# A change to a kernel

A Trainium2 kernel in raw Bass. Each change is traced through the code before it is run; then its result is given, and at the end why.

## The inputs

The reference program's inputs, by name, type and shape:

~~~text
x: float32 [64, 128, 256]
adj: float32 [64, 128, 128]
nodemask: float32 [64, 128]
L0_gnn_Wqk: float32 [256, 512]
L0_gnn_Wv: float32 [256, 256]
L1_gnn_W1: float32 [512, 256]
L1_gnn_b1: float32 [512]
L1_gnn_gamma: float32 [512]
L1_gnn_beta: float32 [512]
L1_gnn_W2: float32 [256, 512]
L1_gnn_b2: float32 [256]
~~~

## The kernel

This version passes the check below. Parts that the changes do not touch are left out, as marked.

~~~python
from contextlib import ExitStack
import concourse.bass as bass
from concourse import mybir
ALU = mybir.AluOpType
ACT = mybir.ActivationFunctionType
F32 = mybir.dt.float32
F32R = mybir.dt.float32r
BF16 = mybir.dt.bfloat16
AX_X = mybir.AxisListType.X
P = 128
EPS = 1e-5
class Group:
    def __init__(self, it, k):
        self.n = it * 2 + k
        self.half = it + k // 2
        self.par = k % 2
def wait(eng, sem, value):
    if isinstance(value, int) and value <= 0:
        return
    eng.wait_ge(sem, value)
def plain(eng, sem):
    eng.wait_ge(sem, 1)
def build_program(nc, x, adj, nodemask, Wqk, Wv, W1, b1, gamma, beta, W2, b2, out):
    B, N, D = x.shape
    DH = W1.shape[0]
    GR = 4
    NG = B // GR
    DC = D // P
    HC = DH // P
    GN = GR * N
    W2N = D + 2
    ALL = (0, 1, 2, 3)
    HALVES = ((0, 1), (2, 3))
    assert N == P and DC == 2 and HC == 4 and GN == 512 and NG % 2 == 0
    with ExitStack() as ctx:
        def sb(name, shape, dt=F32):
            return ctx.enter_context(nc.sbuf_tensor(name, shape, dt))
        def sem(name):
            return ctx.enter_context(nc.semaphore(name))
# ... lines 40 to 124 left out
        ps = ctx.enter_context(nc.psum_tensor("ps", [P, 8, 512], F32))
# ... lines 126 to 134 left out
        LAST_BANK = (0, 1, 2, 3)
        ps_c2 = ps[:, 6:8, :].rearrange("p a (b d) -> p (a b) d", d=D)
        s = {name: sem(name) for name in """
            wqk_loaded wv_loaded w1_loaded vec_loaded w2_loaded b2_loaded ident_zero ident_ready ones_ready consts_ready wqk_tr wqk_copied m_done vec_tr w1_tr w2_tr
            m_hi_ready m_lo_ready wv_hi_ready wv_lo_ready w1_hi_ready w1_lo_ready w2_hi_ready w2_lo_ready
            vec_ready beta_ready w2t_ready w2g_ready w2mean_done w2beta_done w2c_ready cbeta_ready
            xt_done ht_done t_done s_done pt_done v_done wt_done pcol_done g_done z_done w1_done w2_done qt_done c2_done
            xt_ready xt_hi_ready xt_lo_ready tt_ready am_ready w_ready wrow_ready wmax_ready wbias_ready e_ready
            einv_ready prow_ready pcol_ready
            hn_ready ht_ready cnt_ready cnt1_ready be_ready he_ready deg_ready deg1_ready dinv_ready dn_ready pn_ready
            rr_ready gp_ready gp_hi_ready gp_lo_ready r1_ready st1_ready mv1_ready ve1_ready rstd1_ready x1_ready
            zt_hi_ready zt_lo_ready h_ready h_hi_ready h_lo0_ready h_lo_ready sq_ready q1_ready q_ready ssq_ready
            hmu2_ready hvar_ready hve_ready rs_ready u0_ready u_ready u_hi_ready u_lo_ready
            base0_ready base_ready f_ready st2_ready mv2_ready ve2_ready rstd2_ready nmr_ready y_ready y2_ready
# ... lines 149 to 153 left out
        M_LOADS = 3
        block = ctx.enter_context(nc.Block())
        @block.sync
        def _(sp):
            def load(g):
                rows = bass.ds(g.n * GR, GR)
                sp.dma_start(x_in[:, g.par], x[rows].rearrange("b n d -> n b d")).then_inc(x_loaded[g.par], 16)
                sp.dma_start(a_in[:, g.par], adj[rows].rearrange("b n e -> n b e")).then_inc(a_loaded[g.par], 16)
                sp.dma_start(edge_in[:, g.par], adj[rows, 0, :].partition_broadcast(P)).then_inc(m_loaded[g.par], 16)
                sp.dma_start(mask_in[:, g.par], nodemask[rows].partition_broadcast(P)).then_inc(m_loaded[g.par], 16)
                sp.dma_start(mrow_in[:, g.par], nodemask[rows]).then_inc(m_loaded[g.par], 16)
            def load_over(old, new):
                wait(sp, s["mv1_ready"], old.n + 1)
                wait(sp, s["am_ready"], old.n + 1)
                load(new)
            def store(g):
                plain(sp, a_loaded[0])
                sp.wait_ge(s["y_ready"], g.n * GR + GR)
                sp.dma_start(out[bass.ds(g.n * GR, GR)].rearrange("b n d -> n b d"), y[:, g.par]).then_inc(
                    stored[g.par], 16)
            def store_last(g):
                for ks, written in zip(HALVES, (s["y_ready"], s["y2_ready"])):
                    sp.wait_ge(written, (g.n * GR if ks[0] == 0 else 0) + len(ks))
                    sp.dma_start(out[g.n * GR + ks[0]:g.n * GR + ks[-1] + 1].rearrange("b n d -> n b d"),
                                 y[:, g.par, ks[0]:ks[-1] + 1]).then_inc(stored[g.par], 16)
# ... lines 179 to 203 left out
        def _(pe):
            def split_product(o, w, m, first, last):
                for j, (a, b) in enumerate(((1, 0), (0, 1), (0, 0))):
                    mm = nc.tensor.matmul(o, w[a], m[b], start=first and j == 0, stop=last and j == 2)
                return mm
            def warm_up():
                pe.wait_ge(s["ident_ready"], 1)
                for i in range(12):
                    nc.tensor.transpose(ps[:, 7, (i % 4) * P:(i % 4 + 1) * P], ident[:], ident[:])
            def wqk_transposes():
                pe.wait_ge(s["wqk_loaded"], 16)
                for part in range(2):
                    for a in range(DC):
                        for c in range(DC):
                            mm = nc.tensor.transpose(ps[:, 4 + part, a * D + c * P:a * D + (c + 1) * P],
                                                     wqk_raw[:, c, part * D + a * P:part * D + (a + 1) * P], ident[:])
                    mm.then_inc(s["wqk_tr"], 1)
            def m_product():
                pe.wait_ge(s["wqk_copied"], 2)
                for c in range(DC):
                    for a in range(DC):
                        mm = nc.tensor.matmul(ps[:, 6, c * D:(c + 1) * D], wq_t[:, a, c * P:(c + 1) * P],
                                              wk_t[:, a, :], start=a == 0, stop=a == DC - 1)
                mm.then_inc(s["m_done"], 1)
            def w1_transposes():
                pe.wait_ge(s["w1_loaded"], 16)
                for c in range(DC):
                    for hc in range(HC):
                        mm = nc.tensor.transpose(ps[:, 4 + c, hc * P:(hc + 1) * P],
                                                 w1_raw[:, hc, c * P:(c + 1) * P], ident[:])
                mm.then_inc(s["w1_tr"], 1)
                pe.wait_ge(s["vec_loaded"], 16 * 3)
                nc.tensor.transpose(ps[:, 7, 0:3 * HC], vec_rows[:], ident[0:3 * HC, 0:3 * HC]).then_inc(
                    s["vec_tr"], 1)
            def w2_transposes():
                pe.wait_ge(s["w2_loaded"], 16)
                pe.wait_ge(s["vec_ready"], 1)
                for hc in range(HC):
                    for c in range(DC):
                        off = (hc % 2) * D + c * P
                        mm = nc.tensor.transpose(ps[:, 6 + hc // 2, off:off + P],
                                                 w2_raw[:, c, hc * P:(hc + 1) * P], ident[:])
                mm.then_inc(s["w2_tr"], 1)
            def w2_mean():
                pe.wait_ge(s["w1_lo_ready"], 1)
                pe.wait_ge(s["w2g_ready"], 1)
                for hc in range(HC):
                    mm = nc.tensor.matmul(ps[:, 4, 0:D], ones_mean[:], w2_g[:, hc, :], start=hc == 0,
                                          stop=hc == HC - 1)
                mm.then_inc(s["w2mean_done"], 1)
            def w2_beta():
                pe.wait_ge(s["w2t_ready"], 1)
                pe.wait_ge(s["beta_ready"], 1)
                for hc in range(HC):
                    mm = nc.tensor.matmul(ps[:, 5, 0:D], beta_rows[:, hc, :], w2_t[:, hc, :],
                                          start=hc == 0, stop=hc == HC - 1)
                mm.then_inc(s["w2beta_done"], 1)
            def transpose_inputs(m):
                pe.wait_ge(x_loaded[m.par], 16 * (m.half + 1))
                wait(pe, s["r1_ready"], m.n * GR)
                for c in range(DC):
                    for k in range(GR):
                        mm = nc.tensor.transpose(ps_xt[:, c, k * N:(k + 1) * N],
                                                 x_in[:, m.par, k, c * P:(c + 1) * P], ident[:])
                    mm.then_inc(s["xt_done"], 1)
            def transpose_incidence(m):
                pe.wait_ge(s["hn_ready"], m.n + 1)
                wait(pe, s["rr_ready"], m.n)
                wait(pe, s["ssq_ready"], m.n - 1)
                for k in range(GR):
                    mm = nc.tensor.transpose(ps_ht[:, k, :], hn[:, k, :], ident_bf[:])
                mm.then_inc(s["ht_done"], 1)
            def t_product(n):
                pe.wait_ge(s["xt_ready"], n.n * DC + DC)
                for c in range(DC):
                    pe.wait_ge(s["xt_lo_ready"], n.n * DC + c + 1)
                    for co in range(DC):
                        mm = split_product(ps_xt[:, co, :],
                                           (m_hi[:, c, co * P:(co + 1) * P], m_lo[:, c, co * P:(co + 1) * P]),
                                           (xt_hi[:, c, :], xt_lo[:, c, :]), c == 0, c == DC - 1)
                mm.then_inc(s["t_done"], 1)
            def s_product(n):
                pe.wait_ge(s["tt_ready"], n.n + 1)
                pe.wait_ge(s["xt_ready"], n.n * DC + DC)
                wait(pe, s["u0_ready"], n.n * GR - GR)
                for k in range(GR):
                    for c in range(DC):
                        mm = nc.tensor.matmul(ps_s[:, k, :], tt[:, c, k * N:(k + 1) * N], xt[:, c, k * N:(k + 1) * N],
                                              start=c == 0, stop=c == DC - 1)
                mm.then_inc(s["s_done"], 1)
            def p_transposes(n):
                pe.wait_ge(s["pn_ready"], n.n + 1)
                pe.wait_ge(s["ht_ready"], n.n + 1)
                for k in range(GR):
                    mm = nc.tensor.transpose(ps_pt[:, k, :], pn[:, k, :], ident[:])
                mm.then_inc(s["pt_done"], 1)
            def v_product(n, ks):
                for k in ks:
                    for c in range(DC):
                        mm = split_product(ps_v[:, k, :], (xt_hi[:, c, k * N:(k + 1) * N],
                                                           xt_lo[:, c, k * N:(k + 1) * N]),
                                           (wv_hi[:, c, :], wv_lo[:, c, :]), c == 0, c == DC - 1)
                    mm.then_inc(s["v_done"], 1)
            def w_transpose(n):
                pe.wait_ge(s["w_ready"], n.n * GR + GR)
                nc.tensor.transpose(ps[0:GR, 2, 0:N], w_col[:], ident[:]).then_inc(s["wt_done"], 1)
            def p_transpose(n):
                plain(pe, s["ident_ready"])
                pe.wait_ge(s["prow_ready"], n.n + 1)
                nc.tensor.transpose(ps[:, 2, N:N + GR], p_row[:], ident[0:GR, 0:GR]).then_inc(s["pcol_done"], 1)
            def g_product(n):
                pe.wait_ge(s["rr_ready"], n.n + 1)
                pe.wait_ge(s["pcol_ready"], n.n + 1)
                for k in range(GR):
                    mm = nc.tensor.matmul(ps_s[:, k, :], ht[:, k, :], rr[:, k, :], start=True, stop=True)
                mm.then_inc(s["g_done"], 1)
            def z_product(g):
                pe.wait_ge(s["gp_ready"], g.n + 1)
                wait(pe, s["u0_ready"], g.n * GR - 1)
                for k in range(GR):
                    pe.wait_ge(s["x1_ready"], g.n * GR + k + 1)
                    for c in range(DC):
                        mm = nc.tensor.matmul(ps_zt[:, c, k * N:(k + 1) * N], x1[:, g.par, k, c * P:(c + 1) * P],
                                              gp[:, g.par, k, :], start=True, stop=True)
                mm.then_inc(s["z_done"], 1)
            def w1_product(g):
                for hc in range(HC):
                    if hc == 2:
                        wait(pe, s["f_ready"], g.n * GR - GR)
                    for c in range(DC):
                        if hc == 0:
                            pe.wait_ge(s["zt_lo_ready"], g.n * DC + c + 1)
                        mm = split_product(ps[:, W1_BANK[hc], :],
                                           (w1_hi[:, c, hc * P:(hc + 1) * P], w1_lo[:, c, hc * P:(hc + 1) * P]),
                                           (zt_hi[:, c, :], zt_lo[:, c, :]), c == 0, c == DC - 1)
                    mm.then_inc(s["w1_done"], 1)
            def w2_product(g, n, k):
                if k == 2:
                    pe.wait_ge(s["u0_ready"], g.n * GR + 1)
                if k == 3:
                    pe.wait_ge(s["gp_ready"], n.n + 1)
                for hc in range(HC):
                    if k == 0:
                        pe.wait_ge(s["h_lo_ready" if hc else "h_lo0_ready"], g.n * (HC - 1) + hc if hc else g.n + 1)
                    if k == 0 and hc == HC - 1:
                        pe.wait_ge(s["h_ready"], g.n * HC + HC)
                    mm = split_product(ps[:, W2_BANK[k], 0:W2N],
                                       (h_hi[:, hc, k * N:(k + 1) * N], h_lo[:, hc, k * N:(k + 1) * N]),
                                       (w2_hi[:, hc, :], w2_lo[:, hc, :]), hc == 0, hc == HC - 1)
                mm.then_inc(s["w2_done"], 1)
            def q_transposes(g):
                pe.wait_ge(s["q_ready"], g.n + 1)
                pe.wait_ge(s["rr_ready"], g.n + 2)
                for k in range(GR):
                    mm = nc.tensor.transpose(ps_qt[:, k, :], q[:, k * N:(k + 1) * N], ident[:])
                mm.then_inc(s["qt_done"], 1)
            def q_last(g):
                pe.wait_ge(s["q_ready"], g.n + 1)
                for k in range(GR):
                    mm = nc.tensor.transpose(ps[:, 4, k * N:(k + 1) * N], q[:, k * N:(k + 1) * N], ident[:])
                mm.then_inc(s["qt_done"], 1)
            def w2_last(g):
                for hc in range(HC):
                    pe.wait_ge(s["h_lo_ready" if hc else "h_lo0_ready"], g.n * (HC - 1) + hc if hc else g.n + 1)
                    if hc == 0:
                        pe.wait_ge(s["r1_ready"], g.n * GR + GR)
                        pe.wait_ge(s["gp_ready"], g.n + 1)
                        pe.wait_ge(s["ssq_ready"], g.n)
                        pe.wait_ge(s["u0_ready"], g.n * GR)
                    for k in range(GR):
                        mm = split_product(ps[:, LAST_BANK[k], 0:W2N],
                                           (h_hi[:, hc, k * N:(k + 1) * N], h_lo[:, hc, k * N:(k + 1) * N]),
                                           (w2_hi[:, hc, :], w2_lo[:, hc, :]), hc == 0, hc == HC - 1)
                        if hc == HC - 1:
                            mm.then_inc(s["w2_done"], 1)
            def c2_product(g, h_group):
                pe.wait_ge(s["h_ready"], h_group.n * HC + HC)
                pe.wait_ge(s["gp_lo_ready"], g.n + 1)
                pe.wait_ge(s["u_lo_ready"], g.n + 1)
                for k in range(GR):
                    mm = split_product(ps_c2[:, k, :], (gp_hi[:, g.par, k, :], gp_lo[:, g.par, k, :]),
                                       (u_hi[:, k, :], u_lo[:, k, :]), True, True)
                mm.then_inc(s["c2_done"], GR)
            def c2_last(g, ks):
                for k in ks:
                    pe.wait_ge(s["u_ready"], g.n * GR + k + 1)
                    if k == 0:
                        pe.wait_ge(s["f_ready"], g.n * GR)
                    mm = nc.tensor.matmul(ps_c2[:, k, :], gp[:, g.par, k, :], u[:, k, :], start=True, stop=True)
                mm.then_inc(s["c2_done"], len(ks))
            def step(g, n, m, last):
                z_product(g)
                t_product(n)
                transpose_incidence(n)
                w1_product(g)
                s_product(n)
                p_transposes(n)
                v_product(n, (0, 1))
                w_transpose(n)
                v_product(n, (2, 3))
                if last:
                    c2_product(last, g)
                else:
                    pe.wait_ge(s["w2_lo_ready"], 1)
                p_transpose(n)
                w2_product(g, n, 0)
                g_product(n)
                w2_product(g, n, 1)
                w2_product(g, n, 2)
                if m:
                    transpose_inputs(m)
                q_transposes(g)
                w2_product(g, n, 3)
            first = Group(0, 0)
            warm_up()
            transpose_inputs(first)
            wqk_transposes()
            pe.wait_ge(s["ones_ready"], 1)
            transpose_incidence(first)
            m_product()
            w1_transposes()
            pe.wait_ge(s["m_lo_ready"], 1)
            t_product(first)
            w2_transposes()
            s_product(first)
            p_transposes(first)
            pe.wait_ge(s["wv_lo_ready"], 1)
            v_product(first, (0,))
            w_transpose(first)
            v_product(first, (1, 2, 3))
            p_transpose(first)
            g_product(first)
            w2_mean()
            transpose_inputs(Group(0, 1))
            w2_beta()
            pe.wait_ge(s["cbeta_ready"], 1)
            pe.wait_ge(s["w2c_ready"], 1)
            step(Group(0, 0), Group(0, 1), Group(0, 2), None)
            step(Group(0, 1), Group(0, 2), Group(0, 3), Group(0, 0))
            with pe.Fori(1, NG // 2 - 1) as it:
                for k in range(2):
                    step(Group(it, k), Group(it, k + 1), Group(it, k + 2), Group(it - 1, k + 1))
            step(Group(0, NG - 2), Group(0, NG - 1), None, Group(0, NG - 3))
            end = Group(0, NG - 1)
            z_product(end)
            w1_product(end)
            c2_product(Group(0, NG - 2), end)
            w2_last(end)
            q_last(end)
            for ks in HALVES:
                c2_last(end, ks)
        @block.scalar
        def _(act):
            def zt_high(g):
                act.wait_ge(s["z_done"], g.n + 1)
                for c in range(DC):
                    nc.scalar.copy(zt_hi[:, c, :], ps_zt[:, c, :]).then_inc(s["zt_hi_ready"], 1)
            def t_copy(n):
                act.wait_ge(s["t_done"], n.n + 1)
                nc.scalar.copy(tt[:], ps_xt).then_inc(s["tt_ready"], 1)
            def hidden(g, by_block=False):
                for hc in range(HC):
                    act.wait_ge(s["w1_done"], g.n * HC + hc + 1)
                    if hc == 0:
                        wait(act, s["h_lo0_ready"], g.n)
                    if hc == 1:
                        wait(act, s["h_lo_ready"], g.n * (HC - 1))
                    nc.scalar.activation(h[:, hc, :], ps[:, W1_BANK[hc], :], ACT.Relu,
                                         bias=vec_cols[:, hc:hc + 1]).then_inc(s["h_ready"], 1)
                    act.wait_ge(s["h_ready"], g.n * HC + hc + 1)
                    nc.scalar.copy(h_hi[:, hc, :], h[:, hc, :]).then_inc(s["h_hi_ready"], 1)
                    if by_block:
                        if hc == 0:
                            act.wait_ge(s["q1_ready"], g.n)
                        nc.scalar.activation(sq[:, hc, :], h[:, hc, :], ACT.Square).then_inc(s["sq_ready"], 1)
                if not by_block:
                    wait(act, s["q1_ready"], g.n)
                    nc.scalar.activation(sq[:], h[:], ACT.Square).then_inc(s["sq_ready"], HC)
            def final_norm(g, ks=ALL):
                act.wait_ge(s["nmr_ready"], g.n * GR + ks[-1] + 1)
                if ks[0] == 0:
                    wait(act, stored[g.par], 16 * g.half)
                for k in ks:
                    nc.scalar.activation(y[:, g.par, k, :], f[:, k, :], ACT.Identity, bias=nmr[:, k:k + 1],
                                         scale=rstd2[:, k:k + 1]).then_inc(s["y_ready"], 1)
            def softmax_exp(n):
                act.wait_ge(s["wbias_ready"], n.n + 1)
                nc.scalar.activation(e_row[:], w_row[:], ACT.Exp, bias=w_bias[:], scale=1.0 / 16.0,
                                     accum_out=e_sum[:]).then_inc(s["e_ready"], 1)
            def u_copy(g, ks=ALL, bank=W2_BANK):
                for k in ks:
                    act.wait_ge(s["w2_done"], g.n * GR + k + 1)
                    if k == 0:
                        wait(act, s["u_ready"], g.n * GR)
                    nc.scalar.copy(u0[:, k, :], ps[:, bank[k], 0:W2N]).then_inc(s["u0_ready"], 1)
            def u_high(g):
                act.wait_ge(s["u_ready"], g.n * GR + GR)
                wait(act, s["c2_done"], g.n * GR)
                nc.scalar.copy(u_hi[:], u[:]).then_inc(s["u_hi_ready"], 1)
            def g_copy(n):
                act.wait_ge(s["g_done"], n.n + 1)
                wait(act, s["c2_done"], n.n * GR - GR)
                nc.scalar.copy(gp[:, n.par], ps_s).then_inc(s["gp_ready"], 1)
            def g_high(n):
                act.wait_ge(s["gp_ready"], n.n + 1)
                nc.scalar.copy(gp_hi[:, n.par], gp[:, n.par]).then_inc(s["gp_hi_ready"], 1)
            def xt_copy(m, parts=("xt", "high")):
                if "xt" in parts:
                    for c in range(DC):
                        act.wait_ge(s["xt_done"], m.n * DC + c + 1)
                        nc.scalar.copy(xt[:, c, :], ps_xt[:, c, :]).then_inc(s["xt_ready"], 1)
                if "high" in parts:
                    for c in range(DC):
                        act.wait_ge(s["xt_ready"], m.n * DC + c + 1)
                        nc.scalar.copy(xt_hi[:, c, :], xt[:, c, :]).then_inc(s["xt_hi_ready"], 1)
            def step(g, n, m, last, old):
                zt_high(g)
                t_copy(n)
                if last:
                    u_high(last)
                hidden(g)
                softmax_exp(n)
                if old:
                    final_norm(old)
                u_copy(g, (0,))
                g_copy(n)
                g_high(n)
                u_copy(g, (1, 2))
                if m:
                    xt_copy(m)
                u_copy(g, (3,))
            def w2_scaled():
                act.wait_ge(s["w2_tr"], 1)
                nc.scalar.copy(w2_t, ps[:, 6:8, :].rearrange("p a (b d) -> p (a b) d", d=D)).then_inc(
                    s["w2t_ready"], 1)
                act.wait_ge(s["vec_ready"], 1)
                for hc in range(HC):
                    off = (hc % 2) * D
                    ins = nc.scalar.activation(w2_g[:, hc, :], ps[:, 6 + hc // 2, off:off + D], ACT.Copy,
                                               scale=vec_cols[:, HC + hc:HC + hc + 1])
                ins.then_inc(s["w2g_ready"], 1)
            act.dma_start(wqk_raw[:], Wqk.rearrange("(c p) a -> p c a", p=P)).then_inc(s["wqk_loaded"], 16)
            act.dma_start(wv_raw[:], Wv.rearrange("(c p) a -> p c a", p=P)).then_inc(s["wv_loaded"], 16)
            first = Group(0, 0)
            xt_copy(first, ("xt",))
            act.wait_ge(s["wqk_tr"], 1)
            nc.scalar.copy(wq_t, ps[:, 4, :].rearrange("p (a d) -> p a d", a=DC)).then_inc(s["wqk_copied"], 1)
            xt_copy(first, ("high",))
            act.wait_ge(s["m_done"], 1)
            nc.scalar.copy(m_hi[:], ps[:, 6, :].rearrange("p (a d) -> p a d", a=DC)).then_inc(s["m_hi_ready"], 1)
            act.wait_ge(s["wv_loaded"], 16)
            nc.scalar.copy(wv_hi[:], wv_raw[:]).then_inc(s["wv_hi_ready"], 1)
            act.wait_ge(s["w1_tr"], 1)
            nc.scalar.copy(w1_hi[:], ps[:, 4:6, :]).then_inc(s["w1_hi_ready"], 1)
            t_copy(first)
            w2_scaled()
            softmax_exp(first)
            g_copy(first)
            g_high(first)
            xt_copy(Group(0, 1))
            act.wait_ge(s["w2beta_done"], 1)
            nc.scalar.copy(cbeta[:], ps[:, 5, 0:D]).then_inc(s["cbeta_ready"], 1)
            act.wait_ge(s["consts_ready"], 1)
            act.wait_ge(s["w2c_ready"], 1)
            nc.scalar.copy(w2_hi[:, :, 0:D], w2_c[:]).then_inc(s["w2_hi_ready"], 1)
            step(Group(0, 0), Group(0, 1), Group(0, 2), None, None)
            step(Group(0, 1), Group(0, 2), Group(0, 3), Group(0, 0), None)
            with act.Fori(1, NG // 2 - 1) as it:
                for k in range(2):
                    step(Group(it, k), Group(it, k + 1), Group(it, k + 2), Group(it - 1, k + 1), Group(it - 1, k))
            step(Group(0, NG - 2), Group(0, NG - 1), None, Group(0, NG - 3), Group(0, NG - 4))
            end = Group(0, NG - 1)
            zt_high(end)
            u_high(Group(0, NG - 2))
            hidden(end, by_block=True)
            final_norm(Group(0, NG - 3))
            u_copy(end, ALL, LAST_BANK)
            final_norm(Group(0, NG - 2))
            final_norm(end, HALVES[0])
        @block.vector
        def _(dve):
            V = nc.vector
            def w1_low():
                dve.wait_ge(s["w1_hi_ready"], 1)
                V.tensor_tensor(w1_lo[:], ps[:, 4:6, :], w1_hi[:].bitcast(F32), ALU.subtract).then_inc(
                    s["w1_lo_ready"], 1)
            def w2_centred():
                dve.wait_ge(s["w2mean_done"], 1)
                dve.wait_ge(s["w2g_ready"], 1)
                V.tensor_tensor(w2_c[:], w2_g, ps[:, 4, 0:D].unsqueeze(1).to_broadcast([P, HC, D]),
                                ALU.subtract).then_inc(s["w2c_ready"], 1)
            def xt_low(m):
                for c in range(DC):
                    dve.wait_ge(s["xt_hi_ready"], m.n * DC + c + 1)
                    V.tensor_tensor(xt_lo[:, c, :], xt[:, c, :], xt_hi[:, c, :].bitcast(F32),
                                    ALU.subtract).then_inc(s["xt_lo_ready"], 1)
            def final_sum(g, ks=ALL):
                part = slice(ks[0], ks[-1] + 1)
                done = g.n * GR + ks[-1] + 1
                dve.wait_ge(s["c2_done"], done)
                dve.wait_ge(s["base_ready"], g.n + 1)
                if ks[0] == 0:
                    wait(dve, s["y_ready"], g.n * GR)
                V.tensor_tensor(f[:, part], ps_c2[:, part], base[:, part], ALU.add).then_inc(s["f_ready"], len(ks))
            def final_stats(g, ks=ALL):
                part = slice(ks[0], ks[-1] + 1)
                done = g.n * GR + ks[-1] + 1
                dve.wait_ge(s["f_ready"], done)
                for k in ks:
                    ins = V.bn_stats(st2[:, k, :], f[:, k, :])
                ins.then_inc(s["st2_ready"], len(ks))
                plain(dve, s["vec_ready"])
                dve.wait_ge(s["st2_ready"], done)
                for k in ks:
                    ins = V.bn_aggr(mv2[:, k, :], st2[:, k, :])
                ins.then_inc(s["mv2_ready"], len(ks))
                dve.wait_ge(s["mv2_ready"], done)
                V.tensor_scalar(ve2[:, part], mv2[:, part, 1], EPS, None, ALU.add).then_inc(s["ve2_ready"], len(ks))
            def final_bias(g, ks=ALL):
                part = slice(ks[0], ks[-1] + 1)
                dve.wait_ge(s["rstd2_ready"], g.n * GR + ks[-1] + 1)
                V.scalar_tensor_tensor(out=nmr[:, part], in0=mv2[:, part, 0], scalar=-1.0, in1=rstd2[:, part],
                                       op0=ALU.mult, op1=ALU.mult).then_inc(s["nmr_ready"], len(ks))
            def zt_low(g):
                for c in range(DC):
                    dve.wait_ge(s["zt_hi_ready"], g.n * DC + c + 1)
                    V.tensor_tensor(zt_lo[:, c, :], ps_zt[:, c, :], zt_hi[:, c, :].bitcast(F32),
                                    ALU.subtract).then_inc(s["zt_lo_ready"], 1)
            def incidence(m):
                dve.wait_ge(a_loaded[m.par], 16 * (m.half + 1))
                wait(dve, s["pn_ready"], m.n)
                wait(dve, s["ht_done"], m.n)
                V.tensor_scalar(hn[:], a_in[:, m.par], 0.0, None, ALU.not_equal).then_inc(s["hn_ready"], 1)
            def edge_sizes(n):
                dve.wait_ge(s["ht_done"], n.n + 1)
                wait(dve, s["g_done"], n.n)
                V.tensor_copy(ht[:], ps_ht).then_inc(s["ht_ready"], 1)
                dve.wait_ge(s["ht_ready"], n.n + 1)
                V.tensor_reduce(cnt[:], ht[:], AX_X, ALU.add).then_inc(s["cnt_ready"], 1)
                dve.wait_ge(s["cnt_ready"], n.n + 1)
                V.tensor_scalar(cnt1[:], cnt[:], 1.0, None, ALU.max).then_inc(s["cnt1_ready"], 1)
                dve.wait_ge(s["cnt1_ready"], n.n + 1)
                V.reciprocal(be[:], cnt1[:]).then_inc(s["be_ready"], 1)
            def degrees(n):
                dve.wait_ge(s["he_ready"], n.n + 1)
                V.tensor_reduce(deg[:], he[:], AX_X, ALU.add).then_inc(s["deg_ready"], 1)
                dve.wait_ge(s["deg_ready"], n.n + 1)
                V.scalar_tensor_tensor(out=deg1[:], in0=deg[:], scalar=0.0, in1=deg[:], op0=ALU.is_le,
                                       op1=ALU.max).then_inc(s["deg1_ready"], 1)
                dve.wait_ge(s["deg1_ready"], n.n + 1)
                V.reciprocal(deg_inv[:], deg1[:]).then_inc(s["dinv_ready"], 1)
                dve.wait_ge(s["dinv_ready"], n.n + 1)
                V.scalar_tensor_tensor(out=dn[:], in0=deg[:], scalar=0.0, in1=deg_inv[:], op0=ALU.is_gt,
                                       op1=ALU.mult).then_inc(s["dn_ready"], 1)
            def hidden_low(g, hc):
                dve.wait_ge(s["h_hi_ready"], g.n * HC + hc + 1)
                V.tensor_tensor(h_lo[:, hc, :], h[:, hc, :], h_hi[:, hc, :].bitcast(F32),
                                ALU.subtract).then_inc(s["h_lo_ready"], 1)
            def dots(n):
                dve.wait_ge(s["am_ready"], n.n + 1)
                dve.wait_ge(s["s_done"], n.n + 1)
                for k in range(GR):
                    V.tensor_tensor_reduce(dot_junk[:, k, :], ps_s[:, k, :], am[:, k, :], 1.0, 0.0, ALU.mult, ALU.add,
                                           w_col[:, k:k + 1]).then_inc(s["w_ready"], 1)
            def r_scale(n):
                dve.wait_ge(s["pt_done"], n.n + 1)
                dve.wait_ge(s["be_ready"], n.n + 1)
                V.tensor_tensor(rr[:], ps_pt, be[:].unsqueeze(2).to_broadcast([P, GR, N]),
                                ALU.mult).then_inc(s["rr_ready"], 1)
            def softmax_max(n):
                dve.wait_ge(s["wt_done"], n.n + 1)
                V.tensor_tensor(w_row[:], ps[0:GR, 2, 0:N], mrow_in[:, n.par], ALU.mult).then_inc(s["wrow_ready"], 1)
                dve.wait_ge(s["wrow_ready"], n.n + 1)
                V.tensor_reduce(w_max[:], w_row[:], AX_X, ALU.max).then_inc(s["wmax_ready"], 1)
                dve.wait_ge(s["wmax_ready"], n.n + 1)
                V.tensor_scalar(w_bias[:], w_max[:], -1.0 / 16.0, None, ALU.mult).then_inc(s["wbias_ready"], 1)
            def softmax_scale(n):
                dve.wait_ge(s["e_ready"], n.n + 1)
                V.reciprocal(e_inv[:], e_sum[:]).then_inc(s["einv_ready"], 1)
                dve.wait_ge(s["einv_ready"], n.n + 1)
                V.tensor_scalar(p_row[:], e_row[:], e_inv[:], None, ALU.mult).then_inc(s["prow_ready"], 1)
            def residual(n):
                dve.wait_ge(s["pcol_done"], n.n + 1)
                V.tensor_copy(p_col[:], ps[:, 2, N:N + GR]).then_inc(s["pcol_ready"], 1)
                dve.wait_ge(s["pcol_ready"], n.n + 1)
                for k in range(GR):
                    dve.wait_ge(s["v_done"], n.n * GR + k + 1)
                    V.scalar_tensor_tensor(out=r1[:, k, :], in0=ps_v[:, k, :], scalar=p_col[:, k:k + 1],
                                           in1=x_in[:, n.par, k, :], op0=ALU.mult,
                                           op1=ALU.add).then_inc(s["r1_ready"], 1)
            def x1_stats(n):
                for k in range(GR):
                    dve.wait_ge(s["r1_ready"], n.n * GR + k + 1)
                    V.bn_stats(st1[:, k, :], r1[:, k, :]).then_inc(s["st1_ready"], 1)
            def x1_aggregate(n):
                plain(dve, s["vec_ready"])
                dve.wait_ge(s["st1_ready"], n.n * GR + GR)
                for k in range(GR):
                    ins = V.bn_aggr(mv1[:, k, :], st1[:, k, :])
                ins.then_inc(s["mv1_ready"], 1)
                dve.wait_ge(s["mv1_ready"], n.n + 1)
                V.tensor_scalar(ve1[:], mv1[:, :, 1], EPS, None, ALU.add).then_inc(s["ve1_ready"], 1)
            def x1_apply(n):
                dve.wait_ge(s["rstd1_ready"], n.n + 1)
                wait(dve, s["base_ready"], n.n - 1)
                for k in range(GR):
                    V.tensor_scalar(x1[:, n.par, k, :], r1[:, k, :], mv1[:, k, 0:1], rstd1[:, k:k + 1],
                                    ALU.subtract, ALU.mult).then_inc(s["x1_ready"], 1)
            def square_sums(g, q_t):
                dve.wait_ge(s["qt_done"], g.n + 1)
                V.tensor_reduce(ssq[:], q_t, AX_X, ALU.add).then_inc(s["ssq_ready"], 1)
            def square_blocks(g, half):
                dve.wait_ge(s["sq_ready"], g.n * HC + 2 * half + 2)
                V.tensor_tensor(q1[:, half, :], sq[:, 2 * half, :], sq[:, 2 * half + 1, :], ALU.add).then_inc(
                    s["q1_ready"], 1)
                if half == 1:
                    dve.wait_ge(s["q1_ready"], g.n + 2)
                    V.tensor_tensor(q[:], q1[:, 0, :], q1[:, 1, :], ALU.add).then_inc(s["q_ready"], 1)
            def hidden_stats(g, ks=ALL):
                part = slice(ks[0], ks[-1] + 1)
                done = g.n * GR + ks[-1] + 1
                dve.wait_ge(s["u0_ready"], done)
                V.scalar_tensor_tensor(out=hmu2[:, part], in0=u0[:, part, D], scalar=-1.0, in1=u0[:, part, D],
                                       op0=ALU.mult, op1=ALU.mult).then_inc(s["hmu2_ready"], len(ks))
                dve.wait_ge(s["hmu2_ready"], done)
                V.scalar_tensor_tensor(out=hvar[:, part], in0=ssq[:, part], scalar=1.0 / DH, in1=hmu2[:, part],
                                       op0=ALU.mult, op1=ALU.add).then_inc(s["hvar_ready"], len(ks))
                dve.wait_ge(s["hvar_ready"], done)
                V.tensor_scalar(hve[:, part], hvar[:, part], 0.0, EPS, ALU.max, ALU.add).then_inc(
                    s["hve_ready"], len(ks))
            def u_rows(g, ks=ALL):
                dve.wait_ge(s["rs_ready"], g.n * GR + ks[-1] + 1)
                if ks[0] == 0:
                    wait(dve, s["u_lo_ready"], g.n)
                for k in ks:
                    V.scalar_tensor_tensor(out=u[:, k, :], in0=u0[:, k, 0:D], scalar=rs[:, k:k + 1], in1=cbeta[:],
                                           op0=ALU.mult, op1=ALU.add).then_inc(s["u_ready"], 1)
            def step(g, n, m, last, old):
                zt_low(g)
                if last:
                    u_rows(last)
                edge_sizes(n)
                if old:
                    final_sum(old)
                degrees(n)
                if old:
                    final_stats(old)
                for hc in range(1, HC):
                    hidden_low(g, hc)
                dots(n)
                softmax_max(n)
                r_scale(n)
                if old:
                    final_bias(old)
                softmax_scale(n)
                if m:
                    incidence(m)
                residual(n)
                x1_stats(n)
                x1_aggregate(n)
                x1_apply(n)
                if m:
                    xt_low(m)
                square_sums(g, ps_qt)
                hidden_stats(g)
            first = Group(0, 0)
            dve.wait_ge(s["wqk_tr"], 2)
            V.tensor_copy(wk_t, ps[:, 5, :].rearrange("p (a d) -> p a d", a=DC)).then_inc(s["wqk_copied"], 1)
            incidence(first)
            xt_low(first)
            edge_sizes(first)
            dve.wait_ge(s["m_hi_ready"], 1)
            V.tensor_tensor(m_lo[:], ps[:, 6, :].rearrange("p (a d) -> p a d", a=DC), m_hi[:].bitcast(F32),
                            ALU.subtract).then_inc(s["m_lo_ready"], 1)
            dve.wait_ge(s["vec_tr"], 1)
            V.tensor_copy(vec_cols[:], ps[:, 7, 0:3 * HC]).then_inc(s["vec_ready"], 1)
            degrees(first)
            w1_low()
            dots(first)
            softmax_max(first)
            r_scale(first)
            softmax_scale(first)
            incidence(Group(0, 1))
            residual(first)
            x1_stats(first)
            x1_aggregate(first)
            w2_centred()
            x1_apply(first)
            xt_low(Group(0, 1))
            dve.wait_ge(s["cbeta_ready"], 1)
            step(Group(0, 0), Group(0, 1), Group(0, 2), None, None)
            step(Group(0, 1), Group(0, 2), Group(0, 3), Group(0, 0), None)
            with dve.Fori(1, NG // 2 - 1) as it:
                for k in range(2):
                    step(Group(it, k), Group(it, k + 1), Group(it, k + 2), Group(it - 1, k + 1), Group(it - 1, k))
            step(Group(0, NG - 2), Group(0, NG - 1), None, Group(0, NG - 3), Group(0, NG - 4))
            end = Group(0, NG - 1)
            zt_low(end)
            u_rows(Group(0, NG - 2))
            final_sum(Group(0, NG - 3))
            final_stats(Group(0, NG - 3))
            for hc in range(1, HC):
                hidden_low(end, hc)
                if hc == 1:
                    final_bias(Group(0, NG - 3))
                if hc == 2:
                    square_blocks(end, 0)
            square_blocks(end, 1)
            final_sum(Group(0, NG - 2))
            final_stats(Group(0, NG - 2))
            square_sums(end, ps[:, 4, :].rearrange("p (g n) -> p g n", g=GR))
            for ks in HALVES:
                hidden_stats(end, ks)
            final_bias(Group(0, NG - 2))
            for ks in HALVES:
                u_rows(end, ks)
            for ks in HALVES:
                final_sum(end, ks)
                final_stats(end, ks)
            final_bias(end, HALVES[0])
            dve.wait_ge(s["rstd2_ready"], end.n * GR + GR)
            dve.wait_ge(stored[end.par], 16 * end.half)
            for k in HALVES[1]:
                V.tensor_scalar(y[:, end.par, k, :], f[:, k, :], mv2[:, k, 0:1], rstd2[:, k:k + 1], ALU.subtract,
                                ALU.mult).then_inc(s["y2_ready"], 1)
        @block.gpsimd
        def _(pool):
            Q = nc.gpsimd
            def setup():
                Q.memset(ident[:], 0.0).then_inc(s["ident_zero"], 1)
                pool.wait_ge(s["ident_zero"], 1)
                Q.affine_select(out=ident[:], in_=ident[:], compare_op=ALU.not_equal, fill=1.0, base=0,
                                pattern=[[-1, P]], channel_multiplier=1).then_inc(s["ident_ready"], 1)
                pool.wait_ge(s["ident_ready"], 1)
                Q.memset(ones[:], 1.0)
                Q.memset(neg_half[:], -0.5)
                Q.tensor_copy(ident_bf[:], ident[:]).then_inc(s["ones_ready"], 1)
                Q.memset(w2_hi[:, :, D:W2N].bitcast(F32), 1.0 / DH)
                Q.memset(w2_lo[:, :, D:W2N].bitcast(F32), 0.0)
                Q.memset(ones_mean[:], 1.0 / DH).then_inc(s["consts_ready"], 1)
            def weight_parts():
                pool.wait_ge(s["wv_hi_ready"], 1)
                Q.tensor_tensor(wv_lo[:], wv_raw[:], wv_hi[:].bitcast(F32), ALU.subtract).then_inc(s["wv_lo_ready"], 1)
                pool.wait_ge(s["vec_ready"], 1)
                Q.tensor_tensor(beta_rows, vec_cols[:, 2 * HC:3 * HC].unsqueeze(2).to_broadcast([P, HC, P]),
                                ones[:].unsqueeze(1).to_broadcast([P, HC, P]), ALU.mult).then_inc(s["beta_ready"], 1)
            def w2_low():
                pool.wait_ge(s["w2_hi_ready"], 1)
                Q.tensor_tensor(w2_lo[:, :, 0:D], w2_c[:], w2_hi[:, :, 0:D].bitcast(F32),
                                ALU.subtract).then_inc(s["w2_lo_ready"], 1)
            def masked_adj(n):
                pool.wait_ge(m_loaded[n.par], 16 * M_LOADS * (n.half + 1))
                wait(pool, s["w_ready"], n.n * GR)
                Q.tensor_tensor(am[:], a_in[:, n.par], mask_in[:, n.par], ALU.mult).then_inc(s["am_ready"], 1)
            def base_rows_0(g):
                pool.wait_ge(s["x1_ready"], g.n * GR + GR)
                Q.tensor_tensor(base0[:], x1[:, g.par], b2_rows[:].unsqueeze(1).to_broadcast([P, GR, D]),
                                ALU.add).then_inc(s["base0_ready"], 1)
            def base_rows(g):
                pool.wait_ge(s["base0_ready"], g.n + 1)
                wait(pool, s["f_ready"], g.n * GR)
                Q.tensor_tensor(base[:], base0[:], x1[:, g.par], ALU.add).then_inc(s["base_ready"], 1)
            def final_rstd(g, ks=ALL):
                part = slice(ks[0], ks[-1] + 1)
                pool.wait_ge(s["ve2_ready"], g.n * GR + ks[-1] + 1)
                if ks[0] == 0:
                    wait(pool, s["y_ready"], g.n * GR)
                Q.tensor_tensor(rstd2[:, part], ve2[:, part], neg_half[:, part], ALU.pow).then_inc(
                    s["rstd2_ready"], len(ks))
            def edge_weights(n):
                pool.wait_ge(m_loaded[n.par], 16 * M_LOADS * (n.half + 1))
                pool.wait_ge(s["hn_ready"], n.n + 1)
                wait(pool, s["deg_ready"], n.n)
                Q.tensor_tensor(he[:], hn[:], edge_in[:, n.par], ALU.mult).then_inc(s["he_ready"], 1)
            def scaled_incidence(n):
                pool.wait_ge(s["dn_ready"], n.n + 1)
                wait(pool, s["pt_done"], n.n)
                Q.tensor_tensor(pn[:], hn[:], dn[:].unsqueeze(2).to_broadcast([P, GR, N]),
                                ALU.mult).then_inc(s["pn_ready"], 1)
            def square_blocks(g):
                pool.wait_ge(s["sq_ready"], g.n * HC + HC)
                Q.tensor_tensor(q1[:], sq[:, 0:2, :], sq[:, 2:4, :], ALU.add).then_inc(s["q1_ready"], 1)
                pool.wait_ge(s["q1_ready"], g.n + 1)
                wait(pool, s["qt_done"], g.n)
                Q.tensor_tensor(q[:], q1[:, 0, :], q1[:, 1, :], ALU.add).then_inc(s["q_ready"], 1)
            def hidden_low_0(g):
                pool.wait_ge(s["h_hi_ready"], g.n * HC + 1)
                Q.tensor_tensor(h_lo[:, 0, :], h[:, 0, :], h_hi[:, 0, :].bitcast(F32),
                                ALU.subtract).then_inc(s["h_lo0_ready"], 1)
            def u_low(g):
                pool.wait_ge(s["u_hi_ready"], g.n + 1)
                Q.tensor_tensor(u_lo[:], u[:], u_hi[:].bitcast(F32), ALU.subtract).then_inc(s["u_lo_ready"], 1)
            def g_low(n):
                pool.wait_ge(s["gp_hi_ready"], n.n + 1)
                Q.tensor_tensor(gp_lo[:, n.par], gp[:, n.par], gp_hi[:, n.par].bitcast(F32),
                                ALU.subtract).then_inc(s["gp_lo_ready"], 1)
            def hidden_rstd(g, ks=ALL):
                part = slice(ks[0], ks[-1] + 1)
                pool.wait_ge(s["hve_ready"], g.n * GR + ks[-1] + 1)
                if ks[0] == 0:
                    wait(pool, s["u_ready"], g.n * GR)
                Q.tensor_tensor(rs[:, part], hve[:, part], neg_half[:, part], ALU.pow).then_inc(
                    s["rs_ready"], len(ks))
            def x1_rstd(n):
                pool.wait_ge(s["ve1_ready"], n.n + 1)
                Q.tensor_tensor(rstd1[:], ve1[:], neg_half[:], ALU.pow).then_inc(s["rstd1_ready"], 1)
            def step(g, n, last, old):
                edge_weights(n)
                masked_adj(n)
                if last:
                    u_low(last)
                hidden_low_0(g)
                scaled_incidence(n)
                if old:
                    final_rstd(old)
                if last:
                    base_rows_0(last)
                    base_rows(last)
                square_blocks(g)
                x1_rstd(n)
                g_low(n)
                hidden_rstd(g)
            setup()
            first = Group(0, 0)
            edge_weights(first)
            weight_parts()
            scaled_incidence(first)
            masked_adj(first)
            x1_rstd(first)
            g_low(first)
            w2_low()
            pool.wait_ge(s["b2_loaded"], 16)
            step(Group(0, 0), Group(0, 1), None, None)
            step(Group(0, 1), Group(0, 2), Group(0, 0), None)
            with pool.Fori(1, NG // 2 - 1) as it:
                for k in range(2):
                    step(Group(it, k), Group(it, k + 1), Group(it - 1, k + 1), Group(it - 1, k))
            step(Group(0, NG - 2), Group(0, NG - 1), Group(0, NG - 3), Group(0, NG - 4))
            end = Group(0, NG - 1)
            u_low(Group(0, NG - 2))
            hidden_low_0(end)
            final_rstd(Group(0, NG - 3))
            base_rows_0(Group(0, NG - 2))
            base_rows(Group(0, NG - 2))
            final_rstd(Group(0, NG - 2))
            base_rows_0(end)
            for ks in HALVES:
                hidden_rstd(end, ks)
            base_rows(end)
            for ks in HALVES:
                final_rstd(end, ks)
_INS = ['x', 'adj', 'nodemask', 'L0_gnn_Wqk', 'L0_gnn_Wv', 'L1_gnn_W1', 'L1_gnn_b1', 'L1_gnn_gamma', 'L1_gnn_beta',
        'L1_gnn_W2', 'L1_gnn_b2']
def kernel(**inputs):
    import numpy as _np
    import concourse.bacc as _bacc
    from concourse import mybir as _mybir
    from concourse.bass_utils import run_bass_kernel_spmd as _run
    nc = _bacc.Bacc("TRN2", target_bir_lowering=False, num_devices=1)
    arrays, args = {}, []
    for name in _INS:
        a = _np.ascontiguousarray(inputs[name])
        arrays[f"in_{name}"] = a
        args.append(nc.dram_tensor(f"in_{name}", a.shape, _mybir.dt.from_np(a.dtype), kind="ExternalInput").ap())
    shape = inputs['x'].shape
    args.append(nc.dram_tensor("out_x", shape, _mybir.dt.float32, kind="ExternalOutput").ap())
    build_program(nc, *args)
    r = _run(nc, [arrays], core_ids=[0])
    return r.results[0]["out_x"]
~~~

## The check

Each version is built for the chip and then run in the instruction-level simulator with its race detector on. The run must end, and the outputs must be finite and agree with the reference within bounds. A version can fail by a data race, a semaphore race, a deadlock, NaN or inf, wrong values, a read of memory that it has not written, or a refusal by the build. The simulator fills memory that was never written with NaN and refuses most reads of bytes that still belong to an earlier tile. The race detector takes semaphore waits and drains, with what follows from them, as order. Queue order serves between TensorE's matmuls and transposes, except in the row-tile case below; on another engine it does not order a compute instruction's write after an earlier compute instruction's read, whatever the distance. It also counts as data races, when nothing orders them, two engines on one PSUM bank and 32-partition quadrant, reads included; two matmuls from different row tiles of one tiling mode into one bank and quadrant; and two Pool instructions in which different Q7 cores both read or both write the same 16 partitions, the cores being counted from each operand's start partition. A wait on an engine's compute instruction covers its earlier compute instructions. Most reads of SBUF or PSUM bytes last written under another tensor's name are refused, padding included.

## Change 1, to the kernel above

~~~diff
--- before.py
+++ after.py
@@ -364,6 +364,8 @@
                 mm.then_inc(s["qt_done"], 1)
             def w2_last(g):
                 for hc in range(HC):
+                    if hc == HC - 1:
+                        q_last(g)
                     pe.wait_ge(s["h_lo_ready" if hc else "h_lo0_ready"], g.n * (HC - 1) + hc if hc else g.n + 1)
                     if hc == 0:
                         pe.wait_ge(s["r1_ready"], g.n * GR + GR)
@@ -384,7 +386,9 @@
                     mm = split_product(ps_c2[:, k, :], (gp_hi[:, g.par, k, :], gp_lo[:, g.par, k, :]),
                                        (u_hi[:, k, :], u_lo[:, k, :]), True, True)
                 mm.then_inc(s["c2_done"], GR)
-            def c2_last(g, ks):
+            def c2_last(g, ks, h_group=None):
+                if h_group:
+                    pe.wait_ge(s["h_ready"], h_group.n * HC + HC)
                 for k in ks:
                     pe.wait_ge(s["u_ready"], g.n * GR + k + 1)
                     if k == 0:
@@ -447,9 +451,8 @@
             end = Group(0, NG - 1)
             z_product(end)
             w1_product(end)
-            c2_product(Group(0, NG - 2), end)
+            c2_last(Group(0, NG - 2), ALL, end)
             w2_last(end)
-            q_last(end)
             for ks in HALVES:
                 c2_last(end, ks)
         @block.scalar
@@ -574,7 +577,6 @@
             step(Group(0, NG - 2), Group(0, NG - 1), None, Group(0, NG - 3), Group(0, NG - 4))
             end = Group(0, NG - 1)
             zt_high(end)
-            u_high(Group(0, NG - 2))
             hidden(end, by_block=True)
             final_norm(Group(0, NG - 3))
             u_copy(end, ALL, LAST_BANK)
@@ -740,18 +742,19 @@
                                            op0=ALU.mult, op1=ALU.add).then_inc(s["u_ready"], 1)
             def step(g, n, m, last, old):
                 zt_low(g)
+                if old:
+                    final_sum(old)
                 if last:
                     u_rows(last)
+                degrees(n)
                 edge_sizes(n)
                 if old:
-                    final_sum(old)
-                degrees(n)
-                if old:
                     final_stats(old)
-                for hc in range(1, HC):
-                    hidden_low(g, hc)
+                hidden_low(g, 1)
+                hidden_low(g, 2)
                 dots(n)
                 softmax_max(n)
+                hidden_low(g, 3)
                 r_scale(n)
                 if old:
                     final_bias(old)
@@ -799,17 +802,16 @@
             step(Group(0, NG - 2), Group(0, NG - 1), None, Group(0, NG - 3), Group(0, NG - 4))
             end = Group(0, NG - 1)
             zt_low(end)
+            final_sum(Group(0, NG - 3))
             u_rows(Group(0, NG - 2))
-            final_sum(Group(0, NG - 3))
             final_stats(Group(0, NG - 3))
-            for hc in range(1, HC):
-                hidden_low(end, hc)
-                if hc == 1:
-                    final_bias(Group(0, NG - 3))
-                if hc == 2:
-                    square_blocks(end, 0)
+            hidden_low(end, 1)
+            final_bias(Group(0, NG - 3))
+            square_blocks(end, 0)
+            hidden_low(end, 2)
+            final_sum(Group(0, NG - 2))
+            hidden_low(end, 3)
             square_blocks(end, 1)
-            final_sum(Group(0, NG - 2))
             final_stats(Group(0, NG - 2))
             square_sums(end, ps[:, 4, :].rearrange("p (g n) -> p g n", g=GR))
             for ks in HALVES:
@@ -912,8 +914,8 @@
                 masked_adj(n)
                 if last:
                     u_low(last)
+                scaled_incidence(n)
                 hidden_low_0(g)
-                scaled_incidence(n)
                 if old:
                     final_rstd(old)
                 if last:
@@ -940,7 +942,6 @@
                     step(Group(it, k), Group(it, k + 1), Group(it - 1, k + 1), Group(it - 1, k))
             step(Group(0, NG - 2), Group(0, NG - 1), Group(0, NG - 3), Group(0, NG - 4))
             end = Group(0, NG - 1)
-            u_low(Group(0, NG - 2))
             hidden_low_0(end)
             final_rstd(Group(0, NG - 3))
             base_rows_0(Group(0, NG - 2))
~~~

### Trace

1. Hunks, in order.
- PE `w2_last`: `q_last(g)` (PSUM bank 4, `q_ready`, `qt_done`) moves in ahead of hc = 3, and leaves the tail.
- PE `c2_last`: gains `h_group` with a wait on `h_ready`.
- PE tail: `c2_product(Group(0, NG - 2), end)` becomes `c2_last(Group(0, NG - 2), ALL, end)`. It reads `gp` and `u` instead of the split parts, and writes banks 6 and 7.
- ACT tail: `u_high(Group(0, NG - 2))` goes (`u_hi`, `u_hi_ready`).
- DVE `step`: `final_sum(old)` moves before `u_rows(last)`, `degrees` before `edge_sizes`, and `hidden_low(g, 3)` after `softmax_max`.
- DVE tail: `final_sum(NG-3)` moves before `u_rows(NG-2)`, `square_blocks(end, 0)` before `hidden_low(end, 2)`, and `final_sum(NG-2)` before `hidden_low(end, 3)`.
- Pool `step`: `scaled_incidence(n)` moves before `hidden_low_0(g)`.
- Pool tail: `u_low(Group(0, NG - 2))` goes (`u_lo`, `u_lo_ready`).

2. Does `q_last` write bank 4 too soon? Its wait is `q_ready >= NG`. The DVE raises that after both `square_blocks(end, ...)` calls, which need `sq_ready` for all four blocks. Those follow ACT's Relu reads of the W1 banks. The waits at hc = 0 of `w2_last` (`r1_ready`, `gp_ready`, `ssq_ready`, `u0_ready`) still come before it. Only the wait for `h_lo` block 3 now comes later, and that protects `h_lo`, not bank 4. The bank tables are partly left out, but no printed wait guarding bank 4 was lost.

3. Can the moved `q_last` form a circle? Before raising `q_ready`, the DVE now does `final_sum(NG-2)`, which waits `c2_done >= (NG-2)*4+4`. PE's `c2_last(NG-2)` stands ahead of `w2_last`, so the increment can arrive. That call waits `h_ready` = NG*4 from ACT `hidden(end)`, whose blocks need `w1_done`, earlier `h_lo` counts and `q1_ready >= NG-1`. None depends on `w2_last`, so this part runs.

4. `c2_last(NG-2)`: the counts are `u_ready >= (NG-2)*4+k+1`, met by `u_rows(NG-2)`, and `f_ready >= (NG-2)*4`, met by `final_sum(NG-3)`. `c2_done` rises by `len(ks)` = 4, as `c2_product` raised it. `gp` for that parity was completed before `gp_ready >= NG-1`, already awaited in PE's earlier `z_product(NG-2)`. The operands have the same dtypes and layout as the existing end calls. Banks 6 and 7 held W1 output at most, which `h_ready` covers. The write is ordered.

5. DVE `step` order. At g = 2, old = 0 and last = 1. `final_sum(0)` needs `c2_done >= 4`, from `c2_product(0)` in PE step g = 1, and `base_ready >= 1`, from Pool step g = 1. Neither needs `u_rows(1)`. `degrees(n)` needs `he_ready`, the first Pool work of the step. Its write of `deg` follows the previous `dn` instruction, because Pool waited `dn_ready` for `scaled_incidence(n-1)` before it raised the new `he_ready`. The write of `dn` follows Pool's old read by the same increment.

6. Does `edge_sizes`, now after `final_sum`, leave its `ps_ht` read racing with `w1_product` hc = 2, which waits `f_ready`? `transpose_incidence(n)` itself runs before that wait, while `ps_c2` may still be unread, so a passing base cannot have `ps_ht` in banks 6 and 7. `p_transposes` still waits `ht_ready`. The exact view is in the omitted lines.

7. Pool: `scaled_incidence(n)` waits `dn_ready` and `pt_done >= n`. `degrees(n)` precedes every `h_lo` need on the DVE, and `u_low(last)` still follows `u_rows(last)` through ACT's `u_high`. `hidden_low_0(g)` comes later, but PE wants it only at `w2_product(g, n, 0)`. `hidden_low(g, 3)` after `softmax_max` also has no circle: `wt_done` follows `v_product`, ahead of any `w2_product`.

8. Removed producers: who still waits for them? `u_hi_ready` is awaited only by `u_low`, which is removed for the same group. `u_lo_ready` has two kinds of waiter: `c2_product`, and `u_rows`:
`if ks[0] == 0: wait(dve, s["u_lo_ready"], g.n)`.
The diff leaves that line alone.

9. Count `u_lo_ready`. Its only printed increment is in `u_low`. Pool's steps call it with last = 0, then in the loop with last = 2*it+k-1. The first trip (it = 1) gives 1 and 2; the last trip (it = NG/2-2) gives NG-5 and NG-4. The step after the loop gives NG-3. The groups are 0 to NG-3, so NG-2 increments in all. With NG = 8, for instance, the final value is 6.

10. The last waits: `u_rows(NG-2)` waits for NG-2 (6 of 6) and passes. `u_rows(end, (0, 1))` has `g.n` = NG-1, since `Group(0, NG - 1).n = 0*2 + NG - 1`. It waits for 7 where the value stays at 6. The argument is a positive integer for these sizes, so `wait` emits it. The removed call supplied exactly that seventh increment.

11. Consequence: the DVE stops before `u_ready` for `end`. PE's `c2_last(end, (0, 1))` waits `u_ready >= (NG-1)*4+1` and stops; ACT's `final_norm(end, ...)` waits for `nmr_ready`; Pool's `final_rstd(end)` waits for `ve2_ready`; the last store waits for `y_ready`. Nothing on these queues can raise `u_lo_ready`.

12. Weighing: no race emerged in the reordered parts, though some bank views are unprinted. The missing increment is certain on every schedule. The forecast is a hang at the DVE's `u_rows(end, HALVES[0])`, waiting for `u_lo_ready >= NG-1` with only NG-2 increments in the program.

Verdict before the run: it deadlocks (chance of passing: 2 in 100).

### Result

The version deadlocked.

~~~text
DeadlockException: Deadlock detected!
simulate(): machine quiescent with 9 timeline(s) still parked — deadlock:
  The program has branches, so an instruction said to be still to come may never run.
  Core 0: DVE is stuck at I-2780 (TensorScalarPtr, kernel.py:741): u_lo_ready (Sem197) is 14 and must be >= 15. Everything found on this core that adds to it has run; PL I-3035 (TensorTensor, kernel.py:897) is the last in program order.
  Core 0: PE is stuck at I-1525 (EventSemaphore, just before kernel.py:396): u_ready (Sem195) is 60 and must be >= 61. DVE I-2780 (TensorScalarPtr, kernel.py:741) would add 1, but DVE is stuck at it; 3 more instructions would add to it.
  Core 0: PL is stuck at I-3085 (EventSemaphore, just before kernel.py:873): ve2_ready (Sem203) is 60 and must be >= 62. DVE I-2797 (TensorScalarPtr, kernel.py:623) would add 2, but comes 13 instructions after I-2780, where DVE is stuck; 1 more instruction would add to it.
  Core 0: SP is stuck at I-177 (DMACopy, kernel.py:177): y_ready (Sem206) is 60 and must be >= 62. ACT I-1970 (Activation, kernel.py:490) would add 1, but comes 1 instruction after I-1969, where ACT is stuck; 1 more instruction would add to it.
  Core 0: ACT is stuck at I-1969 (EventSemaphore, just before kernel.py:490): nmr_ready (Sem205) is 60 and must be >= 62. DVE I-2811 (TensorScalarPtr, kernel.py:627) would ad
~~~

## Trying a fix

Steps 8 to 10 found this fault. The wait in `u_rows` fits the message with NG = 16: `u_lo_ready` is 14 = NG-2, needed 15 = NG-1. The last reader of `u` is now `c2_last`, so the repair waits for `c2_done`; the message's end is cut.

~~~diff
--- before.py
+++ after.py
@@ -736,6 +736,8 @@
             def u_rows(g, ks=ALL):
                 dve.wait_ge(s["rs_ready"], g.n * GR + ks[-1] + 1)
-                if ks[0] == 0:
+                if ks == ALL:
                     wait(dve, s["u_lo_ready"], g.n)
+                elif ks[0] == 0:
+                    dve.wait_ge(s["c2_done"], g.n * GR)
                 for k in ks:
                     V.scalar_tensor_tensor(out=u[:, k, :], in0=u0[:, k, 0:D], scalar=rs[:, k:k + 1], in1=cbeta[:],
~~~

Only `end` calls `u_rows` with halves. Its first half now waits `c2_done >= (NG-1)*4`, reached when `c2_last(Group(0, NG - 2), ALL, end)` has read `u`; `final_sum(NG-2)` already awaited that count, so no circle arises. ACT's and Pool's older reads of `u` are covered by `u_rows(NG-2)` waiting `u_lo_ready >= NG-2`. The remaining risk is a race in the unprinted bank views or the moved calls, but the run had reached the tail, so passing is likely. Chance of passing: 91 in 100.

The patched version passed the check.

The run confirms that tying the `end` overwrite of `u` to `c2_done` ends the deadlock, with no race reported; the patched version was not run on a chip. The patch cures the fault and gives up no part of the change. It adds no order, since the DVE has already passed that count in `final_sum(Group(0, NG - 2))`. The same wait could stand in the DVE tail, just before the `u_rows(end, ks)` loop.

## Why change 1 failed

The deciding rule is arithmetic from the code: a wait above the sum of all increments never ends. Before the change, the `u_lo_ready` wait in `u_rows` kept `u` from being overwritten while `u_low` still read it; Pool's tail call served the last such wait.

A chip would hang too: the Trainium skill's page "Debugging Trainium Hangs" lists unsatisfiable semaphore waits as a cause of hangs. That is not run.

The trace in hindsight. The forecast was right. Steps 8 to 10 decided it, and they hold. Step 11's chain matches the other four stuck engines.

Steps 2, 4 and 6 rest partly on left-out lines: the bank tables and the `ps_ht` view. The patched version keeps the moved `q_last`, the `c2_last` call and both reordered `step` bodies, and it passed, so the simulator raised no objection to them; this does not settle the chip.

To carry over. When a tail call that increments a semaphore is removed, recount every remaining wait on it, including waits that only protect a buffer from being overwritten. Where a protective wait can no longer be met, see that the overwrite is ordered after the buffer's new reader, by another wait or by one that the engine has already passed.
